# A change to a kernel

A Trainium2 kernel in raw Bass. Each change is traced through the code before it is run; then its result is given, and at the end why.

## The inputs

From the reference program:

~~~python
kernel_name = 'mk_gnn_preln_d2_gnn_r8_2fd842'
~~~

The reference program's inputs, by name, type and shape:

~~~text
x: float32 [6250, 128]
src: int32 [200000]
dst: int32 [200000]
edge_attr_128: float32 [200000, 128]
edge_weight: float32 [200000]
L0_gnn_W: float32 [128, 128]
L0_gnn_a: float32 [1, 256]
L1_gnn_W1: float32 [3, 128, 128]
L1_gnn_b1: float32 [3, 128]
L1_gnn_g_mlp: float32 [3, 128]
L1_gnn_be_mlp: float32 [3, 128]
L1_gnn_W2: float32 [3, 128, 128]
L1_gnn_b2: float32 [3, 128]
L1_gnn_g_out: float32 [3, 128]
L1_gnn_be_out: float32 [3, 128]
~~~

## The kernel

This version passes the check below. Parts that the changes do not touch are left out, as marked.

~~~python
from contextlib import ExitStack
import concourse.bass as bass
from concourse import mybir
ALU = mybir.AluOpType
ACT = mybir.ActivationFunctionType
AX = mybir.AxisListType
# ... lines 7 to 12 stand in the diff
NODES = 6250
EDGES = 200000
LAYERS = 3
BLOCKS = -(-NODES // P)
LAST = NODES - (BLOCKS - 1) * P
COLS = BLOCKS * P
CHUNK = 512
CHUNKS = -(-COLS // CHUNK)
BY_CHUNK = CHUNK // P
TAIL_BLOCKS = 3
SETTLE = 9
PART_LEAD = 2
ELU_AT = 5
TAIL_FROM = BLOCKS - TAIL_BLOCKS
# ... lines 27 to 32 stand in the diff
BY_BANK = CHUNK // ROW
FILLS = -(-BLOCKS // BY_BANK)
# ... lines 35 to 60 left out
G_TILES = 7
G_CHUNKS = BLOCKS // G_TILES
G_HALVES = 2 * G_CHUNKS
BUCKETS = 36
BANK = (0, 1, 2, 3, 4, 0, 1, 5, 2, 3, 0, 1, 4, 5)
HOT = (0, 1, 2, 3, 0, 1, 2)
BANKS, HOTS = max(BANK) + 1, max(HOT) + 1
def since(places):
# ... lines 69 to 77 stand in the diff
WINDOW_AT = 2
LOAD_AT = 6
# ... lines 80 to 82 left out
BY_UNIT = G_CHUNKS
G_UNITS = G_HALVES // BY_UNIT
# ... lines 85 to 87 left out
UNITS = WHOLE_UNITS + 1
# ... lines 89 to 92 left out
U_WINDOW = 64
OTHERS = GROUPS - BUCKETS
FAR_LOADED = 16 * (6 + 1 + REST_U + 2 + T - 1 - TAIL_T)
STEP = 1
# ... lines 97 to 109 left out
def build(nc, x, src, dst, edge_attr, edge_weight, W, a, W1, b1, g_mlp, be_mlp, W2, b2, g_out, be_out, out):
    ctx = ExitStack()
    with ctx:
        def sb(name, shape, dt=F32):
            return ctx.enter_context(nc.sbuf_tensor(name, shape, dt))
        def sem(name):
            return ctx.enter_context(nc.semaphore(name))
        att_rows = nc.dram_tensor("att_rows", (ATT_ROWS, PARTS * ROW), BF16).ap()
# ... lines 118 to 121 left out
        gin_rows = [nc.dram_tensor(f"gin_rows{n}", (NODES, D), F32).ap() for n in range(LAYERS)]
# ... lines 123 to 129 left out
        nodes = sb("nodes", [P, BLOCKS, D])
# ... lines 131 to 140 left out
        ident = sb("ident", [P, P])
# ... lines 142 to 145 left out
        lane_one = sb("lane_one", [P, 1])
# ... lines 147 to 151 left out
        zeros = sb("zeros", [P, 392])
        stat = sb("stat", [P, 7, BLOCKS])
        ln = sb("ln", [P, BLOCKS, 6])
        ln_mv = sb("ln_mv", [P, BLOCKS, 2])
# ... lines 156 to 176 left out
        def placed(name, shape, dt, at):
            size = (2 if dt == BF16 else 4)
            for n in shape[1:]:
                size *= n
            end = at + -(-size // 32) * 32
            assert OVER <= at and end <= TOP, (name, at, end)
            return nc.alloc_sbuf_tensor_at(name, shape, dt, offset=at), end
        SORTED_AT = TOP - 42528
        low, at = placed("low", [P, 2, BLOCKS * GROUPS], F32, SORTED_AT)
        abuf, at = placed("abuf", [P, 2, HALF_T, D], F32, at)
        ridx, at = placed("ridx", [P, GROUPS, T], I32, at)
        att, at = placed("att", [P, BLOCKS, ROW], F32, SORTED_AT)
        unit_dst, at = placed("unit_dst", [P, UNITS, U], F32, at)
        far_by_group, at = placed("far_by_group", [P, OTHERS, T], F32, at)
        assert at <= TOP - 6368
        row_part = ridx[:, :, :].bitcast(F32)
        fld, at = placed("fld", [P, FIELDS, GROUPS, T], BF16, OVER)
        iota_b, at = placed("iota_b", [P, BLOCKS, T], BF16, at)
        hi_bf, at = placed("hi_bf", [P, GROUPS, T], BF16, at)
# ... lines 196 to 198 left out
        src_i, at = placed("src_i", [P, GROUPS, T], I32, SORT_AT)
        dst_i, at = placed("dst_i", [P, GROUPS, T], I32, at)
        wgt, at = placed("wgt", [P, GROUPS, T], F32, at)
        part_i, LAST_AT = placed("part_i", [P, GROUPS, T], I32, at)
        last_part, at = placed("last_part", [P, BLOCKS, ROW], BF16, LAST_AT)
        assert at <= SORTED_AT, (at, SORTED_AT, nc.sbuf_base)
        blk_hot = []
        at = SORT_AT
# ... lines 207 to 209 left out
        scan, at = placed("scan", [P, BLOCKS, OH_T], BF16, at)
        keep_mask, at = placed("keep_mask", [P, BLOCKS, OH_T], BF16, at)
        first_hot, at = placed("pos_hot0", [P, T, P], BF16, at)
        assert at <= LAST_AT, (at, LAST_AT)
        second_hot, at = placed("pos_hot1", [P, T, P], BF16, WORK_AT)
        pos_hot = (first_hot, second_hot)
        second_field, at = placed("field1", [P, FIELDS * BLOCKS, T], BF16, at)
        field = (sums[:, COLUMNS:COLUMNS + FIELDS * BLOCKS * T // 2].bitcast(BF16).rearrange("p (f t) -> p f t", t=T), second_field)
        stage, at = placed("stage", [P, 2, P], F32, at)
# ... lines 219 to 223 left out
        turned_hot, at = placed("turned_hot", [P, 2, GROUPS * P], BF16, OVER)
        val, at = placed("val", [P, A_SLOTS, A_TILES, SUM], F32, at)
        src_hot, at = placed("src_hot", [P, A_SLOTS, A_TILES, P], F32, at)
        h_win, at = placed("h_win", [P, GROUPS, PARTS * ROW], BF16, at)
        z, at = placed("z", [P, 3, A_SLOTS, A_TILES], F32, at)
        lx, at = placed("lx", [P, STEP, ROW], F32, at)
        ly, at = placed("ly", [P, STEP, ROW], F32, at)
        lhot, at = placed("lhot", [P, STEP, P], F32, at)
        lidx, at = placed("lidx", [P, 4, STEP], I32, at)
        lsm, at = placed("lsm", [P, 5, STEP], F32, at)
        own, at = placed("own", [P, TAIL_BLOCKS, D], F32, at)
        elu, at = placed("elu", [P, TAIL_BLOCKS, D], F32, at)
        places, at = placed("places", [P, GROUPS + 1], F32, at)
        list_f, at = placed("list_f", [1, GROUPS + 1], F32, at)
# ... lines 238 to 252 stand in the diff
        attr = sums[:, 0:COLS].rearrange("p (b d) -> p b d", d=D)
        left_over = sums[:, 0:COLUMNS].rearrange("p (g t) -> p g t", t=T)
        two_parts = agg0[:, 0:BLOCKS * ROW].bitcast(BF16).rearrange("p (b t c) -> p b t c", t=2, c=ROW)
        low_lo, low_w = low[:, 0, :], low[:, 1, :]
        ps = ctx.enter_context(nc.psum_tensor("ps", [P, 8, CHUNK], F32))
# ... lines 258 to 263 left out
        s_var, s_std, s_scaled = sem("variance_ready"), sem("deviation_ready"), sem("scale_ready")
        s_normed = [sem(f"normed{n}") for n in range(2)]
        s_turned, s_copied = sem("turned"), sem("turned_copied")
        TURNS = {t: k * CHUNKS for k, t in enumerate(["att_in", "gin_in"] + [f"gin_out{n}" for n in range(LAYERS)])}
# ... lines 268 to 279 left out
        s_thot, s_given, s_zl, s_ez, s_e = sem("turned_hot_ready"), sem("rows_given"), sem("leaky_ready"), sem("exp_ready"), sem("e_ready")
        s_shot, s_val, s_added, s_kept = sem("src_hot_ready"), sem("val_ready"), sem("val_summed"), sem("block_kept")
# ... lines 282 to 290 stand in the diff
        s_ug, s_ua = [sem(f"unit_gathered{k}") for k in range(2)], [sem(f"unit_attr_loaded{k}") for k in range(2)]
        s_uraw, s_umsg, s_uhot, s_usum, s_uagg = sem("unit_raw_ready"), sem("unit_message_ready"), sem("unit_hot_ready"), sem("unit_used"), sem("unit_added")
        s_lg = [{t: sem(f"gleft_{t}{n}") for t in ("loaded", "gathered", "raw", "msg", "hot", "win", "added", "done")} for n in range(LAYERS)]
# ... lines 294 to 296 left out
        s_out = sem("own_rows_loaded_then_out_stored")
# ... lines 298 to 300 left out
            return t[0:FULL * GE].rearrange("(g p t) -> p g t", p=P, t=T)
        def rows_of(t, c):
# ... lines 303 to 308 stand in the diff
            return [(b, LAST if b == BLOCKS - 1 else P) for b in range(4 * c, min(4 * c + 4, BLOCKS))]
        def chunks_before(n, m):
            return (2 * n + m) * CHUNKS
        def kept_by_dve(m, c):
            return m == 1 and c % 3 != 1
        def wait_kept(eng, n, m, c):
# ... lines 315 to 317 left out
            eng.wait_ge(s_mmv if by_dve else s_mmk, count)
        PIECES = ((0, 13), (13, 25), (25, 37), (37, BLOCKS))
        LEFT_READY, LAST_READY = (1, 2, 4, 6), (3, 5, 7, 8)
        ALL_ROWS = 16 * (2 * len(PIECES) + 1)
        def left_of(n):
            begin, end = PIECES[n]
# ... lines 324 to 341 left out
        def normed(eng, c):
            if c % 2 == 0:
                eng.wait_ge(s_normed[1], c // 2 + 1)
            else:
                eng.wait_ge(s_normed[0], CHUNKS + c // 2 + 1)
# ... lines 347 to 355 left out
        def of_place(n, g, k, whole, rest):
            p = half_place(k)
            of_layer = whole * len(range(p, UNITS, 2)) + (rest - whole if (UNITS - 1) % 2 == p else 0)
            last = rest if isinstance(g, int) and unit(g, k) == UNITS - 1 else whole
# ... lines 360 to 366 left out
        def window_at(reg):
# ... lines 368 to 379 stand in the diff
            sp.dma_start(nodes[0:LAST, BLOCKS - 1, :], x[whole:NODES]).then_inc(s_nodes, 16)
# ... lines 381 to 419 left out
            rows = att_rows[0:COLS].rearrange("(b p) c -> p b c", p=P)
            sp.dma_start(att_rows[COLS:ATT_ROWS], zeros[:, 0:PARTS * ROW // 2].bitcast(BF16)).then_inc(s_att_row, 16)
            def store_first(n):
                begin, end = PIECES[n]
# ... lines 424 to 466 left out
            def load_left(columns, done, freed):
                most = listed(rounds_i, slice(0, 1), GROUPS + 1)
                with sp.Fori(0, most) as j:
                    g, steps = listed(group_i, bass.ds(j, 1), GROUPS), listed(steps_i, bass.ds(j, 1), STEPS)
                    with sp.Fori(0, steps) as s:
                        sp.wait_ge(freed, STEPS * j + s + 1)
                        with nc.allow_non_contiguous_dma(reason="one edge to a partition"):
                            for to, of in columns:
                                sp.dma_start(to, of[:, bass.ds(g * T + s * STEP, STEP)]).then_inc(done, 16)
            load_left(((lidx[:, 0, :], left_src), (lidx[:, 1, :], left_dst), (lsm[:, 0, :], left_w), (lsm[:, 1, :], left_u)),
# ... lines 477 to 490 stand in the diff
                             slots[at, :, c * G_TILES * D:(c + 1) * G_TILES * D].rearrange("o p e -> (o p) e")).then_inc(s_attr[c], 16)
            def load_unit(n, i, k):
                sp.wait_ge(s_usum, n * UNITS + unit(i, k) - 1 + 2)
                u = unit(i, k)
                if isinstance(i, int) and u == UNITS - 1:
# ... lines 496 to 498 left out
                else:
                    of = edge_attr[UNITS_AT:REST_AT].rearrange("(u p k) d -> u p (k d)", p=P, k=U)
                    of = of[slice(u, u + 1) if isinstance(u, int) else bass.ds(u, 1)]
                    sp.dma_start(unit_attr[:, half_place(k), :, :].rearrange("p k d -> p (k d)"), of.rearrange("o p e -> (o p) e")).then_inc(s_ua[half_place(k)], 16)
            def load_group(n, i):
                for h in range(G_HALVES):
                    if h % 2 == 0:
                        load_chunk(n, i, h // 2)
                    if h % BY_UNIT == LOAD_AT and unit_at(i, h) is not None:
# ... lines 508 to 516 stand in the diff
                load_group(n, BUCKETS - 1)
                load_left(((gidx[:, 0, :], left_src), (gidx[:, 1, :], left_dst), (gidx[:, 2, :], left_eid), (gsm[:, 0, :], left_v)),
# ... lines 519 to 528 stand in the diff
            pool.memset(ident[:, :], 1.0)
            pool.memset(tri[:, :], 1.0).then_inc(s_const, 1)
            pool.wait_ge(s_const, 1)
            pool.affine_select(out=ident[:, :], in_=ident[:, :], compare_op=ALU.is_equal, fill=0.0,
# ... lines 533 to 548 left out
            for k in range(3):
                first = P - 2 * BLOCKS if k == 0 else 0
# ... lines 551 to 571 left out
            def gather_left(gathers, ready, each, done):
                most = listed(rounds_i, slice(0, 1), GROUPS + 1)
                with pool.Fori(0, most) as j:
                    steps = listed(steps_i, bass.ds(j, 1), STEPS)
                    with pool.Fori(0, steps) as s:
                        pool.wait_ge(ready, 16 * each * (STEPS * j + s + 1))
                        pool.sem_inc(s_pool, 1)
                        for k in range(STEP):
                            for to, of, idx in gathers:
                                pool.indirect_dma_start(out=to[:, k, :], out_offset=None, in_=of,
                                                        in_offset=bass.IndirectOffsetOnAxis(ap=idx[:, k:k + 1], axis=0)).then_inc(done, 16)
# ... lines 583 to 586 left out
            gather_left(((lx, h_rows, lidx[:, 1, :]), (ly, h_rows, lidx[:, 0, :])), s_la["loaded"], 4, s_la["gathered"])
            pool.wait_ge(s_kept, LEFT_AT + 2)
# ... lines 589 to 600 stand in the diff
                            gather_left(((gx, gin_rows[n], gidx[:, 0, :]), (gy, edge_attr, gidx[:, 2, :])), s_lg[n]["loaded"], 4, s_lg[n]["gathered"])
                        u = unit(i, k)
                        pool.wait_ge(s_uraw, n * UNITS + u - 1 + 2)
                        for t in range(tiles_of(i, k)):
                            half = G_HALVES * i + BY_UNIT * k + t - GATHER_LEAD
                            pool.wait_ge(s_used, G_HALVES * (n * BUCKETS + 1) + half)
                            pool.indirect_dma_start(out=unit_x[:, half_place(k), t, :], out_offset=None, in_=gin_rows[n],
                                                    in_offset=bass.IndirectOffsetOnAxis(ap=unit_src[:, u, t:t + 1], axis=0)).then_inc(s_ug[half_place(k)], 16)
        @block.scalar
        def _(act):
            act.wait_ge(s_w_turned, 1)
            act.activation(W_turned[:, :], ps[:, 7, 0:D], ACT.Copy).then_inc(s_w_kept, 1)
            act.wait_ge(s_w_turned, 2)
            act.activation(W_sb[:, D:ROW], ps[:, 7, 0:2], ACT.Copy).then_inc(s_w_kept, 1)
            act.wait_ge(s_var, 1)
            act.activation(stat[:, 4, :], stat[:, 3, :], ACT.Sqrt).then_inc(s_std, 1)
            for c in range(CHUNKS):
                act.wait_ge(s_turned, TURNS["att_in"] + c + 1)
# ... lines 619 to 725 left out
            def settle(p, more):
                act.wait_ge(s_elu, p + 2)
                act.activation(elu[:, 0, :], sums[:, p * SUM:p * SUM + D] if isinstance(p, int) else sums[:, bass.ds(p * SUM, D)], ACT.Exp).then_inc(s_expm, 1)
# ... lines 729 to 737 left out
            for c in range(A_CHUNKS):
                weigh(BLOCKS - 1, c, False)
                if c == ELU_AT:
                    settle(BLOCKS - 1 - LEFT_AT, False)
                    act.dma_start(own[:, :, :], h_rows[TAIL_FROM * P:COLS, 0:D].rearrange("(b p) c -> p b c", p=P)).then_inc(s_out, 16)
            act.wait_ge(s_elu, TAIL_FROM + 2)
            act.activation(elu[:, :, :], sums_of(TAIL_FROM, BLOCKS)[:, :, 0:D], ACT.Exp).then_inc(s_expm, 1)
            act.wait_ge(s_var, 2)
            act.activation(stat[:, 4, :], stat[:, 3, :], ACT.Sqrt).then_inc(s_std, 1)
# ... lines 747 to 753 stand in the diff
                w = width(c)
# ... lines 755 to 781 stand in the diff
                    act.activation(attr[:, first:first + tiles, :], attr[:, first:first + tiles, :], ACT.Relu).then_inc(s_msg, 1)
                def message_of_unit(i, k):
                    tiles = tiles_of(i, k)
                    act.wait_ge(s_uraw, n * UNITS + unit(i, k) + 1 + 2)
                    act.activation(unit_attr[:, half_place(k), 0:tiles, :], unit_attr[:, half_place(k), 0:tiles, :], ACT.Relu).then_inc(s_umsg, 1)
                def left_message():
                    with act.Fori(0, listed(rounds_i, slice(0, 1), GROUPS + 1)) as j:
# ... lines 789 to 807 stand in the diff
                group_of(BUCKETS - 1)
                def keep(m, c):
                    to, w = (flat, agg)[m], width(c)
                    act.wait_ge(s_mm, chunks_before(n, m) + c + 1)
                    act.activation(to[:, c * CHUNK:c * CHUNK + w], ps[:, 4 + c % 4, 0:w], ACT.Identity,
                                   bias=par[:, 3 * m, n:n + 1]).then_inc(s_mmk, 1)
                def normalise(m, c):
                    to, w = (flat, agg)[m], width(c)
# ... lines 816 to 821 stand in the diff
                    act.wait_ge(s_bnv, 2 * n + m + 1)
                    act.activation(bn_t[:, 1:2], bn_t[:, 0:1], ACT.Sqrt).then_inc(s_bns, 1)
                    act.wait_ge(s_bnp, 2 * n + m + 1)
                    for c in range(CHUNKS):
# ... lines 826 to 835 stand in the diff
            def link(ins):
                steps[0] += 1
                ins.then_inc(s_step, 1)
                vec.wait_ge(s_step, steps[0])
            def moments(begin):
                for b in range(begin, BLOCKS):
                    ins = vec.bn_stats(ln[:, b, :], nodes[:, b, :])
# ... lines 843 to 846 left out
                vec.tensor_scalar(stat[:, 3, :], ln_mv[:, :, 1], LN_EPS, None, ALU.add).then_inc(s_var, 1)
            vec.memset(zeros[:, :], 0.0)
            vec.memset(nodes[96:P, BLOCKS - 1, :], 0.0).then_inc(s_pad, 1)
# ... lines 850 to 904 left out
            def leave(n):
                begin, end = PIECES[n]
# ... lines 907 to 910 left out
            def last_of(n):
                begin, end = PIECES[n]
# ... lines 913 to 1006 left out
            def settle(p, c):
# ... lines 1008 to 1010 left out
                rows, total = sums[:, at], sums[:, slice(p * SUM + D, p * SUM + SUM) if isinstance(p, int) else bass.ds(p * SUM + D, 1)]
                node = nodes[:, slice(p, p + 1) if isinstance(p, int) else bass.ds(p, 1), :].rearrange("p o d -> p (o d)")
                done = SETTLE * p
# ... lines 1014 to 1099 left out
            vec.sem_inc(s_la["done"], 1)
            vec.wait_ge(s_list, 1)
            with vec.Fori(0, listed(rounds_i, slice(0, 1), GROUPS + 1)) as j:
                windows = listed(windows_i, bass.ds(j, 1), BLOCKS)
                with vec.Fori(0, listed(steps_i, bass.ds(j, 1), STEPS)) as s:
# ... lines 1105 to 1115 left out
                    with vec.Fori(0, windows) as w:
# ... lines 1117 to 1120 left out
                        part = sums[:, bass.ds(w * SUM, SUM)]
                        vec.tensor_tensor(part, part, ps[:, 7, 0:SUM], ALU.add).then_inc(s_la["added"], 1)
                        vec.wait_ge(s_la["added"], BLOCKS * q + w + 1)
                    vec.sem_inc(s_la["done"], 1)
# ... lines 1125 to 1131 left out
            rows = sums_of(TAIL_FROM, BLOCKS)
# ... lines 1133 to 1138 left out
            vec.wait_ge(s_out, 16 * OWN_LOADS)
# ... lines 1140 to 1151 left out
            link(vec.reciprocal(stat[:, 5, :], stat[:, 4, :]))
            vec.scalar_tensor_tensor(stat[:, 6, :], ln_mv[:, :, 0], -1.0, stat[:, 5, :], ALU.mult, ALU.mult).then_inc(s_scaled, 1)
            vec.memset(agg[:, NODES:AGG_COLS], 0.0)
# ... lines 1155 to 1164 stand in the diff
            vec.sem_inc(s_agg, 1)
            vec.sem_inc(s_uraw, 2)
            vec.sem_inc(s_uagg, 1)
            vec.sem_inc(s_used, G_HALVES)
# ... lines 1169 to 1187 stand in the diff
                    vec.wait_ge(s_used, halves_before + G_HALVES * g + 2 * c + 2 - 2 * HOT_SINCE[c] + G_HALVES)
                    vec.tensor_tensor(dst_hot[:, HOT[c], :, :], iota_one[:, :].unsqueeze(1).to_broadcast([P, G_TILES, P]),
                                      dl.rearrange("p o b -> p (o b)").unsqueeze(2).to_broadcast([P, G_TILES, P]), ALU.is_equal).then_inc(s_dhot, 1)
                def add_attributes(i, h):
                    first, tiles = half_of(h)
                    if h % 2 == 0:
                        vec.wait_ge(s_attr[h // 2], 16 * (n * BUCKETS + i + 1))
                    vec.wait_ge(s_gath, halves_before + G_HALVES * i + h + 1 + G_HALVES)
                    vec.tensor_tensor(attr[:, first:first + tiles, :], ps[:, BANK[h], 0:tiles * D].rearrange("p (b d) -> p b d", d=D),
                                      attr[:, first:first + tiles, :], ALU.add).then_inc(s_pre, 1)
                def add_window(g):
                    vec.wait_ge(s_used, halves_before + G_HALVES * (g + 1) + G_HALVES)
                    base = vec.value_load(base_i[0:1, slice(g, g + 1) if isinstance(g, int) else bass.ds(g, 1)], min_val=0, max_val=NODES - 1)
                    part = agg[:, bass.ds(window_at(base), WINDOW)]
                    vec.tensor_tensor(part, part, ps[:, 7, 0:WINDOW], ALU.add).then_inc(s_agg, 1)
                def add_unit(i, k):
                    u, tiles = unit(i, k), tiles_of(i, k)
# ... lines 1205 to 1212 left out
                def add_unit_window(i, k):
# ... lines 1214 to 1217 left out
                    part = agg[:, bass.ds(window_at(base), U_WINDOW)]
                    vec.tensor_tensor(part, part, ps[:, 6, 0:U_WINDOW], ALU.add).then_inc(s_uagg, 1)
                def add_left():
                    with vec.Fori(0, listed(rounds_i, slice(0, 1), GROUPS + 1)) as j:
                        windows = listed(windows_i, bass.ds(j, 1), BLOCKS)
                        with vec.Fori(0, listed(steps_i, bass.ds(j, 1), STEPS)) as s:
# ... lines 1224 to 1227 left out
                            vec.tensor_tensor(gx[:, :, :], gx[:, :, :], gy[:, :, :], ALU.add).then_inc(s_lg[n]["raw"], 1)
                            with vec.Fori(0, windows) as w:
                                vec.wait_ge(s_lg[n]["raw"], q + 1)
                                vec.scalar_tensor_tensor(ghot[:, :, :], gsm[:, 1, :].unsqueeze(2).to_broadcast([P, STEP, P]), shifts[:, bass.ds(w, 1)],
                                                         iota_row[:, :].unsqueeze(1).to_broadcast([P, STEP, P]), ALU.subtract,
                                                         ALU.is_equal).then_inc(s_lg[n]["hot"], 1)
                                vec.wait_ge(s_lg[n]["win"], BLOCKS * q + w + 1)
                                part = agg[:, bass.ds(w * P, P)]
                                vec.tensor_tensor(part, part, ps[:, 6, 0:P], ALU.add).then_inc(s_lg[n]["added"], 1)
                                vec.wait_ge(s_lg[n]["added"], BLOCKS * q + w + 1)
                            vec.sem_inc(s_lg[n]["done"], 1)
                    vec.sem_inc(s_left_added, 1)
                def group_of(i, more, first=False):
                    last = isinstance(i, int) and i == BUCKETS - 1
                    for h in range(G_HALVES):
                        c = h // 2
                        if last and h == LAST_LEFT:
                            add_left()
                        if h % 2 == 0:
# ... lines 1247 to 1254 stand in the diff
                                turn_sources(i + 1, c + TURN_LEAD - G_HALVES // 2)
                        k = unit_at(i, h)
                        if h == WINDOW_AT and not first:
                            add_window(i - 1)
                        if h == BY_UNIT + KEEP_AT and unit_at(i, 0) is not None:
                            add_unit_window(i, 0)
                        if h == KEEP_AT and not (isinstance(i, int) and (i == 0 or unit_at(i - 1, BY_UNIT) is None)):
# ... lines 1262 to 1271 stand in the diff
                    group_of(i, True)
                group_of(BUCKETS - 1, False)
                add_window(BUCKETS - 1)
                add_unit_window(BUCKETS - 1, 1)
                def keep(m, c):
                    to, w = (flat, agg)[m], width(c)
# ... lines 1278 to 1280 left out
                for m in range(2):
# ... lines 1282 to 1284 left out
                    for c in range(CHUNKS):
# ... lines 1286 to 1289 left out
                        ins = vec.bn_stats(bn[:, c, :], to[:, c * CHUNK:c * CHUNK + w])
# ... lines 1291 to 1293 left out
                    vec.wait_ge(s_bns, 2 * n + m + 1)
                    link(vec.reciprocal(bn_t[:, 2:3], bn_t[:, 1:2]))
# ... lines 1296 to 1311 stand in the diff
                for c in range(CHUNKS):
                    ready(c)
                    if c >= 2:
                        pe.wait_ge(s_copied, TURNS[name] + c - 1)
                    for b, size in blocks_of(c):
                        ins = of(b, size, ps[:, 6 + c % 2, (b % 4) * P:(b % 4 + 1) * P])
                    ins.then_inc(s_turned, 1)
            pe.wait_ge(s_const, 2)
            pe.wait_ge(s_attw, 32)
            pe.transpose(ps[:, 7, 0:D], W_sb[:, 0:D], ident[:, :]).then_inc(s_w_turned, 1)
# ... lines 1322 to 1326 left out
            for b in range(BLOCKS):
                c = b // BY_BANK
                pe.wait_ge(s_copied, b // BY_CHUNK + 1)
# ... lines 1330 to 1418 left out
            def sum_left(ready, hot_ready, done, product):
                with pe.Fori(0, listed(rounds_i, slice(0, 1), GROUPS + 1)) as j:
                    windows = listed(windows_i, bass.ds(j, 1), BLOCKS)
                    with pe.Fori(0, listed(steps_i, bass.ds(j, 1), STEPS)) as s:
                        q = STEPS * j + s
                        with pe.Fori(0, windows) as w:
                            pe.wait_ge(ready, q + 1)
                            pe.wait_ge(hot_ready, BLOCKS * q + w + 1)
                            for k in range(STEP):
                                ins = product(k)
                            ins.then_inc(done, 1)
            pe.wait_ge(s_list, 1)
            sum_left(s_la["val"], s_la["hot"], s_la["win"],
                     lambda k: pe.matmul(ps[:, 7, 0:SUM], lhot[:, k, :], lx[:, k, 0:SUM], start=(k == 0), stop=(k == STEP - 1)))
# ... lines 1433 to 1439 stand in the diff
            pe.sem_inc(s_usum, 2)
            for n in range(LAYERS):
                pe.wait_ge(s_copied, TURNS["gin_in" if n == 0 else f"gin_out{n - 1}"] + CHUNKS)
                halves_before, units_before = n * BUCKETS * G_HALVES, n * UNITS
                def gather(i, h):
                    first, tiles = half_of(h)
                    if h % 2 == 0:
                        pe.wait_ge(s_sturned, (halves_before + G_HALVES * i + h) // 2 + 1 if isinstance(i, int)
# ... lines 1448 to 1459 stand in the diff
                    c = h // 2
                    pe.wait_ge(s_msg, halves_before + G_HALVES * i + h + 1)
                    if h % 2 == 0:
                        pe.wait_ge(s_dhot, halves_before // 2 + G_HALVES // 2 * i + c + 1)
# ... lines 1464 to 1470 left out
                def sum_unit(i, k):
                    u, tiles = unit(i, k), tiles_of(i, k)
# ... lines 1473 to 1482 left out
                def group_of(i, more):
                    last = isinstance(i, int) and i == BUCKETS - 1
                    for h in range(G_HALVES):
                        if last and h == LAST_LEFT:
                            sum_left_messages()
                        if h + G_LEAD < G_HALVES:
                            gather(i, h + G_LEAD)
                        elif more:
                            gather(i + 1, h + G_LEAD - G_HALVES)
                        sum_half(i, h)
                        if h % BY_UNIT == SUM_AT and unit_at(i, h) is not None:
                            if last and unit_at(i, h) == 1:
                                pe.wait_ge(s_left_added, n + 1)
                            sum_unit(i, unit_at(i, h))
                for h in range(G_LEAD):
                    gather(0, h)
                group_of(0, True)
                group_of(1, True)
                with pe.Fori(2, BUCKETS - 1) as i:
                    group_of(i, True)
# ... lines 1503 to 1509 stand in the diff
                        w = width(c)
# ... lines 1511 to 1514 left out
                        pe.matmul(ps[:, 4 + c % 4, 0:w], w_sb[:, n, :], of[:, c * CHUNK:c * CHUNK + w],
# ... lines 1516 to 1535 left out
~~~

## The check

Each version is built for the chip and then run in the instruction-level simulator with its race detector on. The run must end, and the outputs must be finite and agree with the reference within bounds. A version can fail by a data race, a semaphore race, a deadlock, NaN or inf, wrong values, a read of memory that it has not written, or a refusal by the build. The simulator fills memory that was never written with NaN and refuses most reads of bytes that still belong to an earlier tile. The race detector takes semaphore waits and drains, with what follows from them, as order. Queue order serves between TensorE's matmuls and transposes, except in the row-tile case below; on another engine it does not order a compute instruction's write after an earlier compute instruction's read, whatever the distance. It also counts as data races, when nothing orders them, two engines on one PSUM bank and 32-partition quadrant, reads included; two matmuls from different row tiles of one tiling mode into one bank and quadrant; and two Pool instructions in which different Q7 cores both read or both write the same 16 partitions, the cores being counted from each operand's start partition. A wait on an engine's compute instruction covers its earlier compute instructions. Most reads of SBUF or PSUM bytes last written under another tensor's name are refused, padding included.

## Change 1, to the kernel above

~~~diff
--- before.py
+++ after.py
@@ -7,6 +7,7 @@
 F32 = mybir.dt.float32
 I32 = mybir.dt.int32
 BF16 = mybir.dt.bfloat16
+F32R = mybir.dt.float32r
 RED = bass.bass_isa.ReduceOp
 P = 128
 D = 128
@@ -27,6 +28,7 @@
 OWN_LOADS = BLOCKS - TAIL_BLOCKS + 1
 WINDOW = 128
 PARTS = 3
+HALVES = 2
 ROW = D + 2
 SUM = D + 1
 S1, S2 = D, D + 1
@@ -69,9 +71,10 @@
     n = len(places)
     return [next(d for d in range(1, n + 1) if places[(k - d) % n] == places[k]) for k in range(n)]
 BANK_SINCE, HOT_SINCE = since(BANK), since(HOT)
+STAGES = 7
 G_LEAD = 3
 FIRST = 4
-TURN_LEAD = 3
+TURN_LEAD = min(HOT_SINCE)
 ADD_AT = 3
 SUM_AT = 4
 KEEP_AT = 0
@@ -238,15 +241,18 @@
         assert at <= SORTED_AT, (at, SORTED_AT, nc.sbuf_base)
         agg, at = placed("agg", [P, AGG_COLS], F32, OVER)
         flat, at = placed("flat", [P, COLS], F32, at)
-        x_parts, end = placed("x_parts", [P, PARTS, BLOCKS, D], BF16, at)
+        x_high, end = placed("x_high", [P, BLOCKS, D], F32R, at - 4 * COLS)
+        x_low, end = placed("x_low", [P, BLOCKS, D], F32R, at)
         dst_hot, at = placed("dst_hot", [P, HOTS, G_TILES, P], F32, end)
-        src_turned, at = placed("src_turned", [P, BLOCKS * P], BF16, at)
+        src_rows, at = placed("src_rows", [P, BLOCKS * P], BF16, at)
+        src_turned, at = placed("src_turned", [P, HOTS, G_TILES * P], F32R, at)
+        x_stage, _ = placed("x_stage", [P, STAGES, CHUNK], F32, at)
         unit_x, at = placed("unit_x", [P, 2, U, D], F32, at)
         unit_attr, at = placed("unit_attr", [P, 2, U, D], F32, at)
         unit_hot, at = placed("unit_hot", [P, 2, U, U_WINDOW], F32, at)
-        ghot, at = placed("ghot", [P, STEP, P], F32, at)
-        gx, at = placed("gx", [P, STEP, D], F32, at)
-        gy, at = placed("gy", [P, STEP, D], F32, at)
+        of_moments, of_stat = ln[:, :, :].rearrange("p b s -> p (b s)"), stat[:, :, :].rearrange("p k b -> p (k b)")
+        gx, gy = (of_moments[:, k * D:(k + STEP) * D].rearrange("p (s d) -> p s d", d=D) for k in range(2))
+        ghot = of_stat[:, 0:STEP * P].rearrange("p (s d) -> p s d", d=P)
         gidx, at = placed("gidx", [P, 3, STEP], I32, at)
         gsm, at = placed("gsm", [P, 2, STEP], F32, at)
         work = sums[:, 0:COLS]
@@ -282,9 +288,9 @@
         s_z = sem("z_ready")
         s_elu, s_expm, s_settled = sem("elu_in_ready"), sem("elu_exp_ready"), sem("block_settled")
         s_la = {t: sem(f"left_{t}") for t in ("loaded", "gathered", "z", "zl", "ez", "e", "val", "hot", "win", "added", "done", "masked")}
-        s_gin_row = sem("gin_rows_stored")
+        s_gin_row = [sem(f"gin_rows_stored{k}") for k in range(2)]
         s_lo, s_attr = s_win[0:G_CHUNKS], [sem(f"slot_attr_loaded{c}") for c in range(G_CHUNKS)]
-        s_part, s_rest, s_last = sem("part_ready"), sem("rest_ready"), sem("last_part_ready")
+        s_high, s_low = sem("high_part_ready"), sem("low_part_ready")
         s_sturned, s_gath, s_pre, s_msg, s_dhot = sem("src_turned_ready"), sem("rows_gathered"), sem("message_summed"), sem("message_ready"), sem("dst_hot_ready")
         s_used, s_agg = sem("message_used"), sem("window_added")
         s_far = sem("units_loaded_then_far_edges_stored")
@@ -303,6 +309,17 @@
             if c == CHUNKS - 1:
                 return t[0:LAST, c * CHUNK:c * CHUNK + D]
             return t[:, c * CHUNK:(c + 1) * CHUNK].rearrange("p (b d) -> p b d", d=D)
+        def staged(c):
+            if c == CHUNKS - 1:
+                return x_stage[0:LAST, c % STAGES, 0:D]
+            return x_stage[:, c % STAGES, :].rearrange("p (b d) -> p b d", d=D)
+        def part_of(t, c):
+            return t[0:LAST, BLOCKS - 1, :] if c == CHUNKS - 1 else t[:, BY_CHUNK * c:BY_CHUNK * (c + 1), :]
+        def rows_stored(n, c):
+            return 16 * (n * len(range(c % 2, CHUNKS, 2)) + c // 2 + 1)
+        def all_stored(eng, n):
+            for c in (CHUNKS - 2, CHUNKS - 1):
+                eng.wait_ge(s_gin_row[c % 2], rows_stored(n, c))
         def width(c):
             return min(CHUNK, NODES - c * CHUNK)
         def blocks_of(c):
@@ -368,12 +385,18 @@
             return nc.s_assert_within(reg, 0, NODES - 1, skip_runtime_bounds_check_because="a window begins at a destination")
         @block.sync
         def _(sp):
-            def store_rows(to, ready, done):
+            def store_rows(n, of, ready):
                 for c in range(CHUNKS):
                     ready(c)
-                    rows = to[c * CHUNK:min((c + 1) * CHUNK, NODES)]
-                    sp.dma_start(rows if c == CHUNKS - 1 else rows.rearrange("(b p) d -> p b d", p=P),
-                                 rows_of(flat, c)).then_inc(done, 16)
+                    if c >= 2:
+                        sp.wait_ge(s_gin_row[c % 2], rows_stored(n, c - 2))
+                    rows = gin_rows[n][c * CHUNK:min((c + 1) * CHUNK, NODES)]
+                    sp.dma_start(rows if c == CHUNKS - 1 else rows.rearrange("(b p) d -> p b d", p=P), of(c)).then_inc(s_gin_row[c % 2], 16)
+            def store_out(ready):
+                for c in range(CHUNKS):
+                    ready(c)
+                    rows = out[c * CHUNK:min((c + 1) * CHUNK, NODES)]
+                    sp.dma_start(rows if c == CHUNKS - 1 else rows.rearrange("(b p) d -> p b d", p=P), rows_of(flat, c)).then_inc(s_out, 16)
             sp.wait_ge(s_pad, 1)
             whole = (BLOCKS - 1) * P
             sp.dma_start(nodes[:, 0:BLOCKS - 1, :], x[0:whole].rearrange("(b p) d -> p b d", p=P)).then_inc(s_nodes, 16)
@@ -477,14 +500,15 @@
                       s_la["loaded"], s_la["done"])
             for k in range(LOADS_THEN, len(loads)):
                 load_half(k)
-            store_rows(gin_rows[0], lambda c: normed(sp, c), s_gin_row)
+            store_rows(0, lambda c: rows_of(work, c), lambda c: normed(sp, c))
             slots = attr_table[0:TRASH].rearrange("(g p b) d -> g p (b d)", p=P, b=BLOCKS)
             sources = rows_by_group.rearrange("g b s -> g (b s)")
             def load_chunk(n, g, c):
                 at = slice(g, g + 1) if isinstance(g, int) else bass.ds(g, 1)
                 done = n * BUCKETS + g
-                sp.wait_ge(s_gath, G_HALVES * done + 2 * c + 2 - G_HALVES + G_HALVES)
-                sp.dma_start(src_turned[:, c * G_TILES * P:(c + 1) * G_TILES * P],
+                if not isinstance(g, int) or done > 0:
+                    sp.wait_ge(s_sturned, G_CHUNKS * done + c + 1 - G_CHUNKS)
+                sp.dma_start(src_rows[:, c * G_TILES * P:(c + 1) * G_TILES * P],
                              sources[at, c * G_TILES * P:(c + 1) * G_TILES * P].rearrange("o e -> (o e)").partition_broadcast(P)).then_inc(s_lo[c], 16)
                 sp.wait_ge(s_used, G_HALVES * done + 2 * c + 2 - G_HALVES + G_HALVES)
                 sp.dma_start(attr[:, c * G_TILES:(c + 1) * G_TILES, :].rearrange("p b d -> p (b d)"),
@@ -508,9 +532,14 @@
                         load_unit(n, i, unit_at(i, h))
             for k in range(2):
                 sp.wait_ge(s_scat[k], scattered(len(loads) - 1 - (len(loads) - 1 - k) % 2))
-            sp.wait_ge(s_var, 2)
+            sp.wait_ge(s_turned, TURNS["gin_in"] + CHUNKS)
+            sp.wait_ge(s_low, CHUNKS)
+            all_stored(sp, 0)
             load_group(0, 0)
             for n in range(LAYERS):
+                if n > 0:
+                    sp.wait_ge(s_low, CHUNKS * (n + 1))
+                    all_stored(sp, n)
                 load_group(n, 1)
                 with sp.Fori(2, BUCKETS - 1) as i:
                     load_group(n, i)
@@ -519,10 +548,9 @@
                           s_lg[n]["loaded"], s_lg[n]["done"])
                 if n + 1 < LAYERS:
                     load_group(n + 1, 0)
-                to, done = (gin_rows[n + 1], s_gin_row) if n + 1 < LAYERS else (out, s_out)
-                store_rows(to, lambda c: sp.wait_ge(s_copied, TURNS[f"gin_out{n}"] + c + 1), done)
-            for n in range(LAYERS):
-                sp.wait_ge(s_gin_row, 16 * CHUNKS * (n + 1))
+                    store_rows(n + 1, staged, lambda c: sp.wait_ge(s_copied, TURNS[f"gin_out{n}"] + c + 1))
+                else:
+                    store_out(lambda c: sp.wait_ge(s_copied, TURNS[f"gin_out{n}"] + c + 1))
             sp.wait_ge(s_out, 16 * (CHUNKS + OWN_LOADS))
         @block.gpsimd
         def _(pool):
@@ -589,12 +617,8 @@
             for k in range(LOADS_THEN, len(loads)):
                 scatter_half(k)
             for n in range(LAYERS):
-                for c in range(G_CHUNKS):
-                    of = slice(c * G_TILES, (c + 1) * G_TILES)
-                    pool.wait_ge(s_part, 2 * (G_CHUNKS * n + c) + 2)
-                    pool.tensor_tensor(x_parts[:, 2, of, :], unit_x[:, c % 2, :, :], x_parts[:, 1, of, :], ALU.subtract).then_inc(s_last, 1)
-                pool.wait_ge(s_last, G_CHUNKS * (n + 1))
-                pool.wait_ge(s_gin_row, 16 * CHUNKS * (n + 1))
+                pool.wait_ge(s_low, CHUNKS * (n + 1))
+                all_stored(pool, n)
                 for i in range(BUCKETS):
                     for k in [unit_at(i, h) for h in range(0, G_HALVES, BY_UNIT) if unit_at(i, h) is not None]:
                         if i == BUCKETS - 1 and k == 1:
@@ -747,7 +771,7 @@
             act.wait_ge(s_scaled, 1)
             for c in range(0, CHUNKS, 2):
                 for b, _ in blocks_of(c):
-                    ins = act.activation(flat[:, b * D:(b + 1) * D], nodes[:, b, :], ACT.Relu, bias=stat[:, 6, b:b + 1], scale=stat[:, 5, b:b + 1])
+                    ins = act.activation(work[:, b * D:(b + 1) * D], nodes[:, b, :], ACT.Relu, bias=stat[:, 6, b:b + 1], scale=stat[:, 5, b:b + 1])
                 ins.then_inc(s_normed[1], 1)
             def keep_columns(c):
                 act.wait_ge(s_turned, TURNS["gin_in"] + c + 1)
@@ -755,27 +779,12 @@
                 act.activation(agg[:, c * CHUNK:c * CHUNK + w], ps[:, 6 + c % 2, 0:w], ACT.Copy).then_inc(s_copied, 1)
             act.wait_ge(s_small, 128)
             for n in range(LAYERS):
-                rows = flat[:, :].rearrange("p (b d) -> p b d", d=D)
-                def first_part(c):
-                    of = slice(c * G_TILES, (c + 1) * G_TILES)
-                    last = min((c + 1) * G_TILES - 1, BLOCKS - 1) // BY_CHUNK
-                    if n == 0:
-                        for t in (last - 1, last):
-                            normed(act, t)
-                    else:
-                        act.wait_ge(s_copied, TURNS[f"gin_out{n - 1}"] + last + 1)
-                    act.activation(x_parts[:, 0, of, :], rows[:, of, :], ACT.Copy).then_inc(s_part, 1)
-                def second_part(c):
-                    of = slice(c * G_TILES, (c + 1) * G_TILES)
-                    act.wait_ge(s_rest, G_CHUNKS * n + c + 1)
-                    act.activation(x_parts[:, 1, of, :], unit_x[:, c % 2, :, :], ACT.Copy).then_inc(s_part, 1)
-                first_part(0)
-                for c in range(PART_LEAD):
-                    if n == 0:
-                        for t in range(c * CHUNKS // PART_LEAD, (c + 1) * CHUNKS // PART_LEAD):
-                            keep_columns(t)
-                    second_part(c)
-                    first_part(c + 1)
+                if n == 0:
+                    for c in range(CHUNKS):
+                        normed(act, c)
+                        of = slice(BY_CHUNK * c, min(BY_CHUNK * (c + 1), BLOCKS))
+                        act.activation(x_high[:, of, :], work.rearrange("p (b d) -> p b d", d=D)[:, of, :], ACT.Copy).then_inc(s_high, 1)
+                        keep_columns(c)
                 def message(i, h):
                     first, tiles = half_of(h)
                     act.wait_ge(s_pre, G_HALVES * n * BUCKETS + G_HALVES * i + h + 1 + BANKS)
@@ -789,19 +798,14 @@
                         with act.Fori(0, listed(steps_i, bass.ds(j, 1), STEPS)) as s:
                             act.wait_ge(s_lg[n]["raw"], STEPS * j + s + 1)
                             act.activation(gx[:, :, :], gx[:, :, :], ACT.Relu).then_inc(s_lg[n]["msg"], 1)
-                def group_of(i, parts=False):
+                def group_of(i):
                     for h in range(G_HALVES):
                         if isinstance(i, int) and i == BUCKETS - 1 and h == LAST_LEFT:
                             left_message()
                         message(i, h)
-                        c = h // 2 + PART_LEAD
-                        if parts and h % 2 == 1 and c < G_CHUNKS:
-                            second_part(c)
-                            if c + 1 < G_CHUNKS:
-                                first_part(c + 1)
                         if h % BY_UNIT == ADD_AT and unit_at(i, h) is not None:
                             message_of_unit(i, unit_at(i, h))
-                group_of(0, True)
+                group_of(0)
                 group_of(1)
                 with act.Fori(2, BUCKETS - 1) as i:
                     group_of(i)
@@ -816,6 +820,11 @@
                     act.activation(to[:, c * CHUNK:c * CHUNK + w], to[:, c * CHUNK:c * CHUNK + w],
                                    ACT.Identity if m == 1 and n == LAYERS - 1 else ACT.Relu,
                                    bias=bn_t[:, 5:6], scale=bn_t[:, 3:4]).then_inc(s_act, 1)
+                def high_part(c):
+                    act.wait_ge(s_copied, TURNS[f"gin_out{n}"] + c + 1)
+                    if c == CHUNKS - 1:
+                        act.activation(x_high[96:P, BLOCKS - 1, :], zeros[96:P, 0:D], ACT.Copy)
+                    act.activation(part_of(x_high, c), staged(c), ACT.Copy).then_inc(s_high, 1)
                 for c in range(CHUNKS):
                     keep(0, c)
                 for m in range(2):
@@ -826,10 +835,15 @@
                         normalise(m, c)
                         if m == 0 and c >= 2 and not kept_by_dve(1, c - 2):
                             keep(1, c - 2)
+                        if m == 1 and c >= 2 and n + 1 < LAYERS:
+                            high_part(c - 2)
                     if m == 0:
                         for c in range(CHUNKS - 2, CHUNKS):
                             if not kept_by_dve(1, c):
                                 keep(1, c)
+                    elif n + 1 < LAYERS:
+                        for c in range(CHUNKS - 2, CHUNKS):
+                            high_part(c)
         @block.vector
         def _(vec):
             steps = [0]
@@ -1155,10 +1169,10 @@
             for c in range(1, CHUNKS, 2):
                 last = min((c + 1) * BY_CHUNK, BLOCKS)
                 for b in range(c * BY_CHUNK, last):
-                    ins = vec.tensor_scalar(flat[:, b * D:(b + 1) * D], nodes[:, b, :], ln_mv[:, b, 0:1], stat[:, 5, b:b + 1],
+                    ins = vec.tensor_scalar(work[:, b * D:(b + 1) * D], nodes[:, b, :], ln_mv[:, b, 0:1], stat[:, 5, b:b + 1],
                                             ALU.subtract, ALU.mult)
                 link(ins)
-                rows = flat[:, c * CHUNK:last * D]
+                rows = work[:, c * CHUNK:last * D]
                 vec.tensor_scalar(rows, rows, 0.0, None, ALU.max).then_inc(s_normed[0], 1)
             vec.wait_ge(s_small, 128)
             vec.sem_inc(s_pre, BANKS)
@@ -1169,19 +1183,17 @@
             for k in range(2):
                 vec.wait_ge(s_scat[k], scattered(len(loads) - 1 - (len(loads) - 1 - k) % 2))
             for n in range(LAYERS):
-                rows = flat[:, :].rearrange("p (b d) -> p b d", d=D)
                 halves_before, units_before = n * BUCKETS * G_HALVES, n * UNITS
                 vec.sem_inc(s_lg[n]["done"], 1)
-                def rest(c):
-                    of = slice(c * G_TILES, (c + 1) * G_TILES)
-                    vec.wait_ge(s_part, 2 * G_CHUNKS * n + (1 if c == 0 else 2 * c + 1))
-                    if c >= 2:
-                        vec.wait_ge(s_last, G_CHUNKS * n + c - 1)
-                    vec.tensor_tensor(unit_x[:, c % 2, :, :], rows[:, of, :], x_parts[:, 0, of, :], ALU.subtract).then_inc(s_rest, 1)
+                def low_part(c):
+                    vec.wait_ge(s_high, c + 1)
+                    of = slice(BY_CHUNK * c, min(BY_CHUNK * (c + 1), BLOCKS))
+                    vec.tensor_tensor(x_low[:, of, :], work.rearrange("p (b d) -> p b d", d=D)[:, of, :], x_high[:, of, :], ALU.subtract).then_inc(s_low, 1)
                 def turn_sources(i, c):
-                    of = src_turned[:, c * G_TILES * P:(c + 1) * G_TILES * P]
                     vec.wait_ge(s_lo[c], 16 * (n * BUCKETS + i + 1 + A_TILES))
-                    vec.tensor_scalar(of, of, lane_one[:, 0:1], None, ALU.is_equal).then_inc(s_sturned, 1)
+                    vec.wait_ge(s_gath, halves_before + G_HALVES * i + 2 * c + 2 - 2 * HOT_SINCE[c] + G_HALVES)
+                    vec.tensor_scalar(src_turned[:, HOT[c], :], src_rows[:, c * G_TILES * P:(c + 1) * G_TILES * P], lane_one[:, 0:1], None,
+                                      ALU.is_equal).then_inc(s_sturned, 1)
                 def point_targets(g, c):
                     dl = dl_slot[:, :].rearrange("p (b g) -> p g b", g=BUCKETS)
                     dl = dl[:, g:g + 1, c * G_TILES:(c + 1) * G_TILES] if isinstance(g, int) else dl[:, bass.ds(g, 1), c * G_TILES:(c + 1) * G_TILES]
@@ -1247,8 +1259,6 @@
                             point_targets(i, c)
                         add_attributes(i, h)
                         if h % 2 == 1:
-                            if first and c + PART_LEAD < G_CHUNKS:
-                                rest(c + PART_LEAD)
                             if c + TURN_LEAD < G_HALVES // 2:
                                 turn_sources(i, c + TURN_LEAD)
                             elif more:
@@ -1262,10 +1272,11 @@
                             add_unit_window(i - 1, 1)
                         if h % BY_UNIT == ADD_AT and k is not None:
                             add_unit(i, k)
-                rest(0)
+                if n == 0:
+                    for c in range(CHUNKS):
+                        low_part(c)
                 for c in range(TURN_LEAD):
                     turn_sources(0, c)
-                rest(1)
                 group_of(0, True, first=True)
                 group_of(1, True)
                 with vec.Fori(2, BUCKETS - 1) as i:
@@ -1296,16 +1307,25 @@
                     link(vec.tensor_tensor(bn_t[:, 3:4], bn_t[:, 2:3], par[:, 3 * m + 1, n:n + 1], ALU.mult))
                     link(vec.tensor_tensor(bn_t[:, 4:5], bn_mv[:, 0:1], bn_t[:, 3:4], ALU.mult))
                     vec.tensor_tensor(bn_t[:, 5:6], par[:, 3 * m + 2, n:n + 1], bn_t[:, 4:5], ALU.subtract).then_inc(s_bnp, 1)
+                def low_of_staged(c):
+                    vec.wait_ge(s_high, CHUNKS * (n + 1) + c + 1)
+                    vec.wait_ge(s_copied, TURNS[f"gin_out{n}"] + c + 1)
+                    vec.tensor_tensor(part_of(x_low, c), staged(c), part_of(x_high, c), ALU.subtract).then_inc(s_low, 1)
                 name = f"gin_out{n}"
                 for c in range(CHUNKS):
                     vec.wait_ge(s_turned, TURNS[name] + c + 1)
                     of = ps[0:LAST, 6 + c % 2, 0:D] if c == CHUNKS - 1 else ps[:, 6 + c % 2, :].rearrange("p (b d) -> p b d", d=D)
                     if n == LAYERS - 1:
                         at = nodes[0:LAST, BLOCKS - 1, :] if c == CHUNKS - 1 else nodes[:, BY_CHUNK * c:BY_CHUNK * (c + 1), :]
-                        ins = vec.tensor_tensor(rows_of(flat, c), of, at, ALU.add)
+                        vec.tensor_tensor(rows_of(flat, c), of, at, ALU.add).then_inc(s_copied, 1)
                     else:
-                        ins = vec.tensor_copy(rows_of(flat, c), of)
-                    ins.then_inc(s_copied, 1)
+                        if c >= STAGES:
+                            vec.wait_ge(s_gin_row[(c - STAGES) % 2], rows_stored(n + 1, c - STAGES))
+                        vec.tensor_copy(staged(c), of).then_inc(s_copied, 1)
+                        if c >= 1:
+                            low_of_staged(c - 1)
+                if n + 1 < LAYERS:
+                    low_of_staged(CHUNKS - 1)
         @block.tensor
         def _(pe):
             def turn(name, of, ready):
@@ -1433,7 +1453,7 @@
             with pe.Fori(LEFT_AT, BLOCKS - 1) as b:
                 block_of(b, True)
             block_of(BLOCKS - 1, False)
-            turn("gin_in", lambda b, size, to: pe.transpose(to[:, 0:P], flat[:, b * D:(b + 1) * D], ident[:, :]),
+            turn("gin_in", lambda b, size, to: pe.transpose(to[:, 0:P], work[:, b * D:(b + 1) * D], ident[:, :]),
                  lambda c: normed(pe, c))
             pe.wait_ge(s_small, 128)
             pe.sem_inc(s_gath, G_HALVES)
@@ -1448,12 +1468,12 @@
                                    else halves_before // 2 + G_HALVES // 2 * i + h // 2 + 1)
                     pe.wait_ge(s_pre, halves_before + G_HALVES * i + h + 1 - BANK_SINCE[h] + BANKS)
                     if isinstance(i, int) and i == 0 and h < G_HALVES:
-                        pe.wait_ge(s_last, G_CHUNKS * n + h // 2 + 1)
+                        pe.wait_ge(s_low, CHUNKS * n + (first + tiles - 1) // BY_CHUNK + 1)
                     for k in range(tiles):
                         b = first + k
-                        for part in range(PARTS):
-                            ins = pe.matmul(ps[:, BANK[h], k * D:(k + 1) * D], src_turned[:, b * P:(b + 1) * P], x_parts[:, part, b, :],
-                                            start=(k == 0 and part == 0), stop=(k == tiles - 1 and part == PARTS - 1))
+                        hot = src_turned[:, HOT[h // 2], b % G_TILES * P:(b % G_TILES + 1) * P]
+                        pe.matmul(ps[:, BANK[h], k * D:(k + 1) * D], hot, x_high[:, b, :], start=(k == 0), stop=False)
+                        ins = pe.matmul(ps[:, BANK[h], k * D:(k + 1) * D], hot, x_low[:, b, :], start=False, stop=(k == tiles - 1))
                     ins.then_inc(s_gath, 1)
                 def sum_half(i, h):
                     first, tiles = half_of(h)
@@ -1503,7 +1523,6 @@
                 group_of(BUCKETS - 1, False)
                 pe.wait_ge(s_agg, (n + 1) * BUCKETS + 1)
                 pe.wait_ge(s_uagg, (n + 1) * UNITS + 1)
-                pe.wait_ge(s_gin_row, 16 * CHUNKS * (n + 1))
                 for m in range(2):
                     of, w_sb = (agg, W1_sb) if m == 0 else (flat, W2_sb)
                     for c in range(CHUNKS):
~~~

### Trace

1. Diff in order.
   - F32R, HALVES and STAGES=7 are added; TURN_LEAD becomes min(HOT_SINCE).
   - x_parts becomes x_high (over flat's bytes) and x_low. src_turned becomes src_rows plus a four-slot F32R src_turned. x_stage lies over the unit buffers. gx/gy become views of ln, and ghot a view of stat.
   - s_gin_row is split by parity; s_high and s_low replace s_part, s_rest and s_last.
   - SP: the `gin_rows` stores come from work or x_stage; load_chunk and load_group waits change.
   - Pool: its part work goes.
   - ACT: x_high writes. DVE: x_low writes, staging, turned slots.
   - PE: two F32R products per block; one s_gin_row wait is removed.

2. Sizes. COLS = 49*128 = 6272, so flat and x_high take 25088 B. That is a multiple of 32, so `at - 4 * COLS` is flat's start. x_parts took 37632 B and x_low takes 25088 (-12544); src_turned adds 4*896*4 = 14336; ghot, gx and gy release 1536. The net is +256 B, and TOP is not printed. x_stage is 7*2048 = 14336 B. U is 7, since the old code matched unit_x[:, c % 2] to seven blocks, so unit_x and unit_attr (7168 B each) are exactly covered. ln holds 294 floats against 256 needed; stat holds 343 against 128. Semaphores: four go, four come.

3. Operands. ACT writes x_high in F32R, DVE writes x_low and the hot slots in F32R, and PE reads both sides as F32R. The hot side is 0 or 1. High plus residual keeps the value close. The Trainium skill names float32r matmuls but states no rule that these break. In PSUM, start is set only at k==0 on the high product; the low product adds, and later columns find clear bits and overwrite.

4. Layer 0 bytes. Can attr loads overwrite work too early? attr and work are both sums. SP first waits `s_turned` for all 13 gin_in chunks (PE reads), `s_low` 13 (ACT and DVE reads) and all_stored(0). Those are all the readers. ACT takes chunk c as normed, x_high, then keep_columns; PE needs only s_copied two chunks back, so no cycle forms.

5. Row stores. Even chunks number 7 and odd ones 6. Chunk 2 waits for 16 on semaphore 0 before issuing, so only one DMA is in flight per semaphore. This respects the Trainium skill's DMA rule that an intermediate count can mix two transfers. all_stored in layer 0 waits 96 and 112, which are the full totals.

6. Hot slots. HOT = (0,1,2,3,0,1,2) gives HOT_SINCE = (3,3,3,7,4,4,4), so TURN_LEAD stays 3. turn_sources(0,0) waits s_gath 0+2-6+14 = 10, and PE's initial increment is 14. For slot distance 3, turning chunk c+3 waits for gathers through chunk c, which add_attributes at h=2c+1 has already required. No deadlock. Middle trip i=10, c=4: 140+10-8+14 = 156, chunk 0 of that group gathered, the previous user of slot 0.

7. src_rows reuse. Its only reader is turn_sources. The reload waits s_sturned 7*done+c+1-7, the same chunk one group earlier. The first trip needs none beyond the phase waits of step 4. The last group leaves 7*36 for the next layer's group 0, which meets its wait.

8. Does load_group(n+1,0), issued before the staged stores, fill unit_attr and then lose it to x_stage? The unit_at lines are left out. The old code bears on it: gathers waited for all of s_last, which needed rest(6) at h=9, so an add_unit at h=3 of group 0 would have deadlocked; k=0 is absent there. For k=1, the printed guard `unit_at(i - 1, BY_UNIT) is None` and the peeled group_of(1) fit a group 0 with no unit, since otherwise group 1 would be the general body. This is strong inference, not proof. Units from group 1 on are loaded after `s_low` CHUNKS*(n+1) and all_stored(sp, n). Pool waits likewise before writing unit_x.

9. Old unit readers against staging. DVE's copy into slot 0 waits s_turned from PE, whose earlier sum_unit reads are covered. DVE's own add_unit reads lie behind semaphores passed since. Next-layer unit reads take bytes rewritten under the unit names.

10. Slot reuse in x_stage. At c=7 DVE waits for the store of chunk 0. ACT's read of chunk 0 is covered by the s_high wait inside low_of_staged(0). DVE's own read in low_of_staged(0) needs more than queue order: low_of_staged(5), in iteration 6, waits s_copied for copy 5, which follows low_of_staged(0) on DVE. It is covered. c=12 reuses slot 5 after chunk 5 in the same way.

11. Cycle in the layer tail? ACT high_part(c-2) follows normalise(1,c) and needs copy c-2; copy c-2 needs PE's turn, low_of_staged(c-4) before it and, from chunk 7 on, the store seven chunks back. low_of_staged(c-1) needs high_part(c-1), which ACT reaches after normalise(c+1). The chain always advances. The last low_of_staged(12) meets high_part(12) after the ACT loop. s_high reaches 13*(n+2).

12. x_high over flat. Its writes follow copied chunks, hence all m=1 matmuls that read flat, and DVE's bn_stats of flat lie before s_bnv. The later keep(0,c) into flat waits s_mm, after PE's gathers. The dropped s_gin_row wait in PE guarded stores out of flat; those stores now leave work or x_stage.

13. Block 48. LAST = 106. high_part(12) writes zeros to partitions 96-127, then rows 0-105, so 96-105 are written twice by adjacent ACT instructions with no wait. Is that a race? The check's stated exclusion for non-TensorE queues is a write after an earlier read; here both are writes. The Trainium skill calls ScalarE strict FIFO, but it does not say that this settles write completion. This stays a real risk. PE's read is ordered through the second instruction's s_high, which covers the first. x_low rows 106-127 keep layer 0's finite values under x_low, and hot rows there are zero.

14. ghot, gx and gy. The last readers of stat are the normalisations before s_high and s_low, and ln is last read before them, in `moments`; Pool waits s_low, and DVE's use comes 35 groups later. PE's gather for group 0 waits s_low by block: h=0 needs its first blocks, and h=13 needs (48)//4+1 = 13. Good.

15. Weighing. No certain fault was found. The riskiest access is x_stage over unit_attr, closed for group 1 onward by the s_low and all_stored waits and for group 0 only by inference. Next is the double ACT write to x_high at partitions 96-105, which would be a data race if same-queue writes are not taken as ordered. The forecast is a pass, with a race as the main alternative.

Verdict before the run: it passes the check (chance of passing: 66 in 100).

### Result

The version failed with a data race.

~~~text
RaceCondition: Single-core race (core 0)
WRITE(x_high_92) without proper synchronization with prior op WRITE(x_high_92) which is Activation instruction #6334, but this WRITE is only synchronized with Activation instructions through #6332.
Prior Instruction I-15338 : ACT Activation wait:S[turned_copied]>=39 out=[dt.float32r@x_high_92_set+608256:[[6272, 32], [1, 128]]] in=[dt.float32@zeros_set+37632:[[392, 32], [1, 128]], 0, 1, 0] func=ActivationFunctionType.Copy 
Current Instruction I-15339 : ACT Activation out=[dt.float32r@x_high_92_set+6144:[[6272, 106], [1, 128]]] in=[dt.float32@x_stage_97_set+2560:[[3584, 106], [1, 128]], 0, 1, 0] func=ActivationFunctionType.Copy  update:S[high_part_ready]++1
~~~

## Trying a fix

Step 13 found this: I-15338 zeroes `x_high` partitions 96-127 and I-15339 writes 0-105, unwaited. The wait for 39 = 26+13 marks layer 0's `high_part(12)`. The zeros are needed, but earlier: from `high_part(0)`, `s_high` and `s_copied` order them without a new semaphore.

~~~diff
--- before.py
+++ after.py
@@ -823,5 +823,5 @@
                 def high_part(c):
                     act.wait_ge(s_copied, TURNS[f"gin_out{n}"] + c + 1)
-                    if c == CHUNKS - 1:
+                    if c == 0:
                         act.activation(x_high[96:P, BLOCKS - 1, :], zeros[96:P, 0:D], ACT.Copy)
                     act.activation(part_of(x_high, c), staged(c), ACT.Copy).then_inc(s_high, 1)
~~~

DVE waits for a later `s_high` before copying chunk 12, and ACT waits for that copy, so the zero write is ordered before `high_part(12)`. At chunk 0 the matmuls that read `flat` have finished, since `normalise(1, 0)` needs all of their sums. Counts and space stay the same. The remaining risks are the `x_stage` overlay on the unit buffers in later layers and the final values, neither reached by the first run. Chance of passing: 80 in 100.

The patched version passed the check.

The run confirms that ordering the zero write through the later `s_high` and `s_copied` waits removes the race, and that the layers after it run and the values agree; the patched version was not run on a chip. It cures the fault: the same zeros are written once in each layer but the last, at `high_part(0)`, with no new wait or semaphore, and nothing of the change is given up. No other printed place shows the slip.

## Why change 1 failed

The deciding rule comes from the check: semaphore waits and drains, with what follows from them, are order, and queue order is granted between TensorE's matmuls and transposes, except in the row-tile case. Two ScalarE writes to the same bytes need a semaphore wait, direct or through another engine, or a drain between them.

Before the change the lines were safe because each ScalarE part write covered its own seven whole blocks, all 128 partitions, once a layer. No separate padding write into `x_parts` is printed.

On a chip the harm is unclear. The Trainium skill's PSUM page calls the ScalarE queue strict FIFO, which is issue order and not by itself proof of how two writes land.

The trace in hindsight. Step 13 reached the exact pair and the ten shared partitions, then left it as "a real risk", and step 15 ranked it below `x_stage` over `unit_attr`. The error was in reading the check. It took the sentence about "a write after an earlier read" as the only limit on queue order outside TensorE. The check first says that order comes from semaphore waits and drains, and grants queue order to TensorE's matmuls and transposes, except in the row-tile case. Nothing granted it to two ScalarE writes.

The code gave the same warning: DVE's chained steps go through `link`, whose `vec.wait_ge(s_step, steps[0])` separates instructions on one engine. The first activation had no `then_inc`, and the second followed it directly, so no wait could cover the first before the second.

Step 15's "No certain fault was found" was therefore false: no schedule supplies the missing order. The recounted sizes, `HOT_SINCE`, store totals and slot reuse in steps 2, 5, 6 and 10 hold. The `unit_attr` overlap, closed only by inference in step 8, stands unchanged in the patched version, where the check reported nothing.

To carry over. When a change pads a partial block with one ScalarE or VectorE write and fills it with another, compute both partition ranges from the real row count. If they overlap, look for a semaphore wait, direct or through another engine, or a drain between the two, because this check did not take ScalarE queue order as ordering two writes.
